# A change to a kernel

A Trainium2 kernel in Tile. Each change is traced through the code before it is run; then its result is given, and at the end why.

## The inputs

From the reference program:

~~~python
kernel_name = 'mk_flamingo_gated_d2_seqx_r4_ec4d10'
~~~

The reference program's inputs, by name, type and shape:

~~~text
x: float32 [4, 1024, 256]
ctx_1024: float32 [4, 77, 256]
mask_BxSxS2_bk0: bool [4, 1024, 77]
mask_1x1xSxS2_bk0: bool [1, 1, 1024, 77]
g_xattn: float32 [2]
g_ffn: float32 [2]
L0_xattn_Wq: float32 [256, 256]
L0_xattn_Wk: float32 [256, 256]
L0_xattn_Wv: float32 [256, 256]
L0_ffn_A: float32 [6, 100, 16]
L0_ffn_B: float32 [6, 16, 256]
L0_ffn_w_gate: float32 [256, 6]
L0_ffn_wt_w: float32 [256, 256]
L0_ffn_wt_b: float32 [256]
L0_ffn_wd_w: float32 [256, 256]
L0_ffn_wd_b: float32 [256]
L0_ffn_scale: float32 [1]
L1_xattn_Wv: float32 [16, 16]
L1_xattn_Wk: float32 [16, 16]
L1_xattn_Wq: float32 [16, 16]
L1_xattn_Wo: float32 [256, 256]
L1_xattn_bo: float32 [256]
L1_ffn_g_info: float32 [12, 2, 256]
L1_ffn_W_qkv: float32 [256, 768]
L1_ffn_W_proj: float32 [256, 256]
L1_ffn_b_proj: float32 [256]
~~~

## The kernel

This version passes the check below. Parts that the changes do not touch are left out, as marked.

~~~python
import math
from contextlib import ExitStack
import concourse.bass as bass
import concourse.tile as tile
from concourse import bass_isa, mybir
from concourse._compat import with_exitstack
from concourse.masks import make_identity
F32 = mybir.dt.float32
U8 = mybir.dt.uint8
BF16 = mybir.dt.bfloat16
AF = mybir.ActivationFunctionType
ALU = mybir.AluOpType
AX = mybir.AxisListType
PSUM = bass.MemoryType.PSUM
P = 128
B, S, C, S2 = 4, 1024, 256, 77
T = S // P
H, D, G, J = 16, 16, 4, 4
E, L = 6, 100
REG = 5
NQ = S + REG
CH = 512
LEAD = 12
EPS = 1e-5
ORDERED = ("PE", "DVE", "Activation", "Pool")
BIG = 2.0**100
EXP_ZERO = math.log(2.0**-126)
LOG_EPS = math.log(2.0**-23)
def bc(ap, axis, n):
    ap = ap.unsqueeze(axis)
    shape = list(ap.shape)
    shape[axis] = n
    return ap.to_broadcast(shape)
def drain(gen):
    for _ in gen:
        pass
class Plan:
    GAP = 200
    def __init__(self):
        self.work, self.size = [], {}
    def add(self, run, weights, after=(), take=(), give=()):
        self.work.append((run, weights, [a for a in after if a is not None], take, give))
        return len(self.work) - 1
    def run(self):
        n = len(self.work)
        end, where = [0] * n, [None] * n
# ... lines 47 to 49 left out
        for i, (_, _, after, _, give) in enumerate(self.work):
# ... lines 51 to 57 left out
        now = {}
        for _ in range(n):
            best = None
            for i in ready:
                _, weights, after, take, _ = self.work[i]
                at = 0
                for name in take:
                    if len(ring[name]) >= self.size[name]:
# ... lines 66 to 68 left out
                        at = max(at, freed[key])
# ... lines 70 to 95 left out
def block_kernel(ctx: ExitStack, tc: tile.TileContext, t_in: dict, out: bass.AP):
    nc = tc.nc
    pe, ve, se, gp = nc.tensor, nc.vector, nc.scalar, nc.gpsimd
    keep = ctx.enter_context(tc.tile_pool(name="keep", bufs=1))
    X = [keep.tile([P, T, C], F32, name=f"x{b}", tag=f"x{b}") for b in range(B)]
    XT = keep.tile([P, 2, B * S], F32, name="xt_last", tag="xt_last")
# ... lines 102 to 113 left out
    ident = keep.tile([P, P], F32, name="ident", tag="ident")
    make_identity(nc, ident)
    ones = keep.tile([2, P], F32, name="ones", tag="ones")
# ... lines 117 to 122 left out
    tg = keep.tile([P, 4], F32, name="tg", tag="tg")
    se.activation(tg, gates, AF.Tanh)
    w_qkv = keep.tile([P, 2, 3, C], F32, name="w_qkv", tag="w_qkv")
# ... lines 126 to 131 left out
    w_proj = keep.tile([P, 2, C], F32, name="w_proj", tag="w_proj")
# ... lines 133 to 146 left out
    val = keep.tile([P, B * T], F32, name="val", tag="val")
    gp.tensor_copy(val.rearrange("p (b t) -> p b t", t=T), bc(valid, 1, B))
    off = keep.tile([P, B * T], F32, name="off", tag="off")
# ... lines 150 to 156 left out
    ss_all = keep.tile([P, B * T, H], F32, name="ss_all", tag="ss_all")
    dot_all = keep.tile([P, B * T, H], F32, name="dot_all", tag="dot_all")
    with ExitStack() as abc:
        wts = abc.enter_context(tc.tile_pool(name="wts", bufs=1))
# ... lines 161 to 184 left out
        scale = load(wts, "moe_scale", [P, 1], lambda a: a.partition_broadcast(P))
# ... lines 186 to 219 left out
        ps = bank("ps_bt", [P, 2, P])
# ... lines 221 to 224 left out
        ps = bank("ps_bwt", [P, 2, P])
# ... lines 226 to 232 left out
        ps = bank("ps_wall", [P, C])
# ... lines 234 to 239 left out
        ps = bank("ps_av0", [L, P])
# ... lines 241 to 247 left out
        ps = bank("ps_g", [P, P])
        pe.matmul(ps, wk1, wq1, start=True, stop=True)
# ... lines 250 to 282 left out
        ve.tensor_tensor(qgn, qgn, bc(nrm, 2, D), ALU.mult)
        ve.tensor_scalar_mul(qgn, qgn, 1.0 / H)
        w_sim = wts.tile([P, 2, C + H], F32, name="w_sim", tag="w_sim")
        for c in range(2):
            w_c = w_qkv[:, c, 0, :].rearrange("p (h d) -> p h d", d=D)
            ve.tensor_copy(w_sim[:, c, 0:C], w_qkv[:, c, 0, :])
            ve.tensor_tensor(sq, w_c, qgn, ALU.mult)
            ve.tensor_reduce(w_sim[:, c, C : C + H], sq, AX.X, ALU.add)
        setup.close()
        tmp = abc.enter_context(tc.tile_pool(name="tmp", bufs=2))
# ... lines 293 to 296 left out
        plan = Plan()
        plan.size = {
            "bank": 4, "wide": 2, "xn": 4, "xnp": 3, "two": 2, "w": 2, "z": 2, "rows": 2,
            "p1": 3, "pt": 2, "o1": 2, "sq": 1, "s0": 1, "v0n": 1,
# ... lines 301 to 303 left out
        def copy(e, dst, src):
            (se.copy if e == ACT else ve.tensor_copy)(dst, src)
        def scaled(e, dst, src, by):
            if e == ACT:
                se.activation(dst, src, AF.Copy, scale=by)
            else:
                ve.tensor_scalar(dst, src, by, None, ALU.mult)
        def times(e, dst, a, b_):
            (gp if e == POOL else ve).tensor_tensor(dst, a, b_, ALU.mult)
# ... lines 313 to 325 left out
        nm2_all, den2_all = stat("nm2_all", [NTL, H]), stat("den2_all", [NTL, H])
        nm0_all, den0_all = stat("nm0_all", [B]), stat("den0_all", [B])
        def layer_norm(n, b, m, after, reads=(), keep_xn=None):
            q, xb, t0 = b * T + 2 * m, X[b], 2 * m
# ... lines 330 to 339 left out
            def shifts(_):
                ve.scalar_tensor_tensor(shift, mv[:, :, 0], -1.0, rstd, ALU.mult, ALU.mult)
            def norm(e):
                to = got["xn"] = (
                    tmp.tile([P, 2, C], F32, name="xn", tag="xn", bufs=plan.size["xn"])
                    if keep_xn
                    else tmp.tile([P, 2, C], F32, name="xnp", tag="xnp", bufs=plan.size["xnp"])
                )
                for i in range(2):
                    src = xb[:, t0 + i, :]
                    if e == ACT:
                        se.activation(
                            to[:, i, :], src, AF.Identity, bias=shift[:, i : i + 1], scale=rstd[:, i : i + 1]
                        )
                    else:
                        ve.tensor_scalar(
                            to[:, i, :], src, mv[:, i, 0:1], rstd[:, i : i + 1], ALU.subtract, ALU.mult
                        )
            def turn(_):
                ps = got["ps"] = bank("ps_xt", [P, 2, 2 * P])
                for i in range(2):
                    for c in range(2):
                        pe.transpose(ps[:, c, i * P : i * P + P], got["xn"][:, i, c * P : c * P + P], ident)
            def out_(e):
                at = b * S + t0 * P
                copy(e, XT[:, :, at : at + 2 * P], got["ps"])
# ... lines 366 to 373 left out
        def first_layer(b):
            xb, xt = X[b], XT[:, :, b * S : b * S + S]
# ... lines 376 to 378 left out
            halves = []
            for h in range(2):
                def score(_, h=h):
                    if h not in got and "s" not in got:
                        got["s"] = tmp.tile([S2, S], F32, name="s0", tag="s0", bufs=1)
# ... lines 384 to 394 left out
                i1 = plan.add(
                    score,
                    {PE: 1770},
                    xts[2 * h : 2 * h + 2] + (halves[-1:] if h else []),
# ... lines 399 to 402 left out
                halves.append(plan.add(out_, both(585, 685), [i1], give=[("bank", i1)]))
            def mask(_):
                ve.copy_predicated(got["s"], mask0[:, b, :], tiny.to_broadcast([S2, S]))
                ve.tensor_reduce(nmax, got["s"], AX.X, ALU.max, negate=True)
            def exps(_):
                se.activation(got["s"], got["s"], AF.Exp, bias=nmax, accum_out=den)
            def value(_):
                ve.reciprocal(den, den)
                v = got["v"] = tmp.tile([S2, C], F32, name="v0n", tag="v0n", bufs=1)
                ve.tensor_scalar(v, v0[:, b, :], den, tg[:S2, 0:1], ALU.mult, ALU.mult)
            i2 = plan.add(mask, {DVE: 2600}, halves)
            i3 = plan.add(exps, {ACT: 1150}, [i2])
            i4 = plan.add(value, {DVE: 600}, [i3], take=["v0n"])
            done = []
            for m in range(T // 2):
# ... lines 418 to 422 left out
                def add_(_, m=m):
                    x2 = xb[:, 2 * m : 2 * m + 2, :]
                    ve.tensor_tensor(x2, x2, got["o", m], ALU.add)
                i5 = plan.add(weigh0, {PE: 900}, [i4], take=["bank"], give=[("s0", s_at), ("v0n", i4)])
                done.append(plan.add(add_, {DVE: 690}, [i5], give=[("bank", i5)]))
            return done, xts, halves
        def experts(b, g, after, reads):
            xb, xt = X[b], XT[:, :, b * S + g * N : b * S + g * N + N]
# ... lines 431 to 435 left out
            def ranks(_):
                two = act.tile([P, 2, N], F32, name="two", tag="two", bufs=plan.size["two"])
                got["xbt"], got["own"] = two[:, 0, :], two[:, 1, :]
# ... lines 439 to 441 left out
            def ranks_out(e):
                copy(e, got["xbt"], got["ps"])
            def gates_(_):
                ps = got["psg"] = bank("ps_g", [P, GT, E])
                for i in range(GT):
                    pe.transpose(ps[:, i, :], got["xbt"][0:E, i * P : i * P + P], ident[0:E, 0:E])
            def first_of(_):
                ps = got["psg"]
                ve.tensor_reduce(top, ps, AX.X, ALU.max)
                ve.tensor_tensor(pick, ps, bc(top, 2, E), ALU.is_equal)
                ve.tensor_tensor(pick, pick, bc(first, 1, GT), ALU.mult)
                ve.tensor_reduce(top, pick, AX.X, ALU.max)
                ve.tensor_tensor(pick, pick, bc(top, 2, E), ALU.is_equal)
            def spread(_):
                r = got["rows"] = rows_of[rows_taken[0] % plan.size["rows"]]
                rows_taken[0] += 1
                gp.tensor_copy(
                    r[:, :, 32:P].rearrange("p t (e r) -> p t e r", e=E), bc(pick, 3, 16)
                )
            def own_turn(_):
                ps = got["pso"] = bank("ps_own", [P, GT, P])
                for i in range(GT):
                    pe.transpose(ps[:, i, :], got["rows"][:, i, :], ident)
            def own_out(e):
                copy(e, got["own"], got["pso"].rearrange("p t n -> p (t n)"))
            def keep_own(e):
                times(e, got["xbt"], got["xbt"], got["own"])
            def logits(_):
# ... lines 470 to 472 left out
                w = act.tile([P, 2, N], F32, name="w", tag="w", bufs=plan.size["w"])
                got["a"] = w[:, 0, 0 : GT * L].rearrange("p (t l) -> p t l", l=L)
                got["at"], got["um"] = w[0:L, 1, :], w[:, 0, :]
            def greatest_(_):
                ve.tensor_reduce(nmax, got["psl"], AX.X, ALU.max, negate=True)
            def exps(_):
                for i in range(GT):
                    se.activation(
# ... lines 481 to 486 left out
            def inverse(_):
                ve.reciprocal(den, den)
            def normal(e):
                times(e, got["a"], got["a"], bc(den, 2, L))
            def a_turn(_):
                ps = got["psa"] = bank("ps_at", [L, GT, P])
                for i in range(GT):
                    pe.transpose(ps[:, i, :], got["a"][:, i, :], ident)
            def a_out(e):
                copy(e, got["at"], got["psa"].rearrange("l t n -> l (t n)"))
            def back(_):
                ps = got["psu"] = bank("ps_u", [P, N])
                pe.matmul(ps, a_val, got["at"], start=True, stop=True)
            def back_out(_):
                times(DVE, got["um"], got["psu"], got["own"])
# ... lines 502 to 519 left out
            for m in range(GT // 2):
                def outputs(_, m=m):
                    y = got["y", m] = bank("ps_y", [P, 2, C])
                    for i in range(2):
                        tok = slice((2 * m + i) * P, (2 * m + i + 1) * P)
                        for c in range(2):
                            pe.matmul(y[:, i, :], xt[:, c, tok], wd_t[:, c, :], start=c == 0, stop=False)
                        pe.matmul(y[:, i, :], got["um"][:, tok], w_all, start=False, stop=True)
                    got["z", m] = tmp.tile([P, 2, C], F32, name="z", tag="z", bufs=plan.size["z"])
                def z_out(e, m=m):
                    scaled(e, got["z", m], got["y", m], scale)
                def floor(_, m=m):
                    z = got["z", m]
                    low = tmp.tile([P, 2, C], U8, name="low", tag="low", bufs=2)
                    ve.tensor_scalar(low, z, EXP_ZERO, None, ALU.is_lt)
                    ve.copy_predicated(z, low, bc(log_eps.to_broadcast([P, C]), 1, 2))
# ... lines 536 to 538 left out
                def add_(_, m=m):
                    x2 = xb[:, t0 + 2 * m : t0 + 2 * m + 2, :]
                    ve.scalar_tensor_tensor(x2, got["z", m], tg[:, 2:3], x2, ALU.mult, ALU.add)
# ... lines 542 to 548 left out
        def by_heads(b, m, after, reads):
            xb = X[b]
            n4, xt_at, _ = layer_norm(2, b, m, [after], reads)
            def bias_out(_):
                x2 = xb[:, 2 * m : 2 * m + 2, :]
                gp.tensor_tensor(x2, x2, bc(bo, 1, 2), ALU.add)
            biased_at = plan.add(bias_out, {POOL: 1270}, [n4])
            users, done = [], []
            for t in (2 * m, 2 * m + 1):
                q, at = b * T + t, b * S + t * P
                xt = XT[:, :, at : at + P]
                nmax, den = nm2_all[:, q, :], den2_all[:, q, :]
                got = {}
                halves = []
                for c in range(2):
                    def score(_, c=c, t=t, xt=xt, got=got):
                        if c == 0:
                            got["p"] = act.tile([P, H, S2], F32, name="p1", tag="p1", bufs=plan.size["p1"])
                        ps = got[c] = ps2.tile([P, 2, 512], F32, name="ps_e", tag="wide")
                        for r in range(2):
                            pe.matmul(
                                ps[:, r, 0 : J * S2], ident_h, bc(bias1[:, t, :], 1, J), start=True, stop=False
# ... lines 571 to 579 left out
                    def greatest_(_, c=c, got=got, nmax=nmax):
                        ve.tensor_reduce(
                            nmax[:, 8 * c : 8 * c + 8].rearrange("p (r j) -> p r j", r=2),
                            got[c][:, :, 0 : J * S2].rearrange("p r (j k) -> p r j k", k=S2),
                            AX.X,
# ... lines 585 to 587 left out
                    def exps(_, c=c, got=got, nmax=nmax, den=den):
                        for i in range(2 * J):
                            r, j = divmod(i, J)
                            h = 8 * c + i
                            se.activation(
# ... lines 593 to 607 left out
                    halves.append(plan.add(exps, {ACT: 2450}, [i2], give=[("wide", i1)]))
                    users.append(i1)
                def inverse(_, den=den):
                    ve.reciprocal(den, den)
                def normal(e, got=got, den=den):
                    times(e, got["p"], got["p"], bc(den, 2, S2))
                i3 = plan.add(inverse, {DVE: 240}, halves)
                i4 = plan.add(normal, {POOL: 2250}, [i3])
                turned = []
                for g in range(G):
                    def turn(_, g=g, got=got):
                        if g == 0:
                            got["pt"] = act.tile([S2, H, P], F32, name="pt", tag="pt", bufs=plan.size["pt"])
                        ps = got["t", g] = bank("ps_pt", [S2, J, P])
                        for j in range(J):
                            pe.transpose(ps[:, j, :], got["p"][:, J * g + j, :], ident)
                    def turn_out(e, g=g, got=got):
                        copy(e, got["pt"][:, J * g : J * g + J, :], got["t", g])
                    i5 = plan.add(
# ... lines 627 to 629 left out
                        take=["bank"] if g else ["bank", "pt"],
# ... lines 631 to 635 left out
                def weigh1(_, got=got):
                    ps = got["o_ps"] = bank("ps_av", [P, 2, P])
                    for e in range(2):
                        for i in range(2):
                            for j in range(J):
                                h = 8 * e + 2 * j + i
                                pe.matmul(
                                    ps[32 * j : 32 * j + 32, e, :],
                                    v1[:, b, h, :],
                                    got["pt"][:, h, :],
# ... lines 646 to 648 left out
                    got["o"] = tmp.tile([P, 2, P], F32, name="o1", tag="o1", bufs=plan.size["o1"])
                def weigh_out(e, got=got):
                    copy(e, got["o"], got["o_ps"])
# ... lines 652 to 655 left out
                def add_(_, t=t, got=got):
                    x1 = xb[:, t, :]
                    ve.scalar_tensor_tensor(x1, got["y"], tg[:, 1:2], x1, ALU.mult, ALU.add)
                i6 = plan.add(weigh1, {PE: 1100}, turned, take=["bank", "o1"], give=[("pt", pt_at)])
# ... lines 660 to 664 left out
            q, at = b * T + 2 * m, b * S + 2 * m * P
            def queries(_):
                ps = got["q"] = ps2.tile([P, 2, 512], F32, name="ps_q", tag="wide")
                for i in range(2):
                    for c in range(2):
                        pe.matmul(
                            ps[:, i, 0 : C + H],
                            XT[:, c, at + i * P : at + i * P + P],
# ... lines 673 to 676 left out
                got["sq"] = tmp.tile([P, 2, C], F32, name="sq", tag="sq", bufs=plan.size["sq"])
            def square(_):
                se.activation(got["sq"], got["q"][:, :, 0:C], AF.Square)
            def dots(_):
                ve.tensor_copy(dot_all[:, q : q + 2, :], got["q"][:, :, C : C + H])
            def sums_(_):
                ve.tensor_reduce(
                    ss_all[:, q : q + 2, :].rearrange("p t h -> p (t h)"),
                    got["sq"].rearrange("p i (h d) -> p (i h) d", d=D),
                    AX.X,
                    ALU.add,
                )
            i1 = plan.add(queries, {PE: 2000}, [xt_at], take=["wide", "sq"])
            i2 = plan.add(square, {ACT: 600}, [i1], give=[("wide", i1)])
            i3 = plan.add(dots, {DVE: 190}, [i1], give=[("wide", i1)])
            i4 = plan.add(sums_, {DVE: 690}, [i2], give=[("sq", i1)])
            for i in range(2):
                def power(_, i=i):
                    ss = ss_all[:, q + i, :]
                    gp.tensor_tensor(ss, ss, mhalf.to_broadcast([P, H]), ALU.pow)
                plan.add(power, {POOL: 2720}, [i4])
        for b in range(B):
            done, _, reads = first_layer(b)
            for g in range(2):
                done2, users = experts(b, g, done, reads)
                for i in range(2):
                    by_heads(b, 2 * g + i, done2[i], users)
        ctx.enter_context(tc.manual_schedule(engines={getattr(mybir.EngineType, e) for e in ORDERED}))
        with tc.manual_schedule():
            plan.run()
# ... lines 707 to 714 stand in the diff
    KT = [last.tile([P, S], F32, name=f"kt{i}", tag=f"kt{i}") for i in range(SLOTS)]
# ... lines 716 to 745 stand in the diff
            for k in range(3):
# ... lines 747 to 830 stand in the diff
        gp.affine_select(
            by_group, by_group, [[32, G], [REG, J], [0, D]], ALU.is_ge, 0.0, base=REG - 1, channel_multiplier=-1
        )
        by_group = half5.rearrange("p (g j) r -> p g j r", g=G)
        gp.affine_select(
# ... lines 836 to 856 stand in the diff
        for h in range(2):
            ps = rbank("ps_rs", [P, CH])
            for g in range(G):
                pe.matmul(
                    ps[32 * g : 32 * g + 32, :],
                    qr[:, g, :],
                    KT[(b * G + g) % SLOTS][:, h * CH : h * CH + CH],
                    start=True,
                    stop=True,
                )
# ... lines 867 to 880 stand in the diff
                t = t4 * T // 2 + i
# ... lines 882 to 904 stand in the diff
        yield
    greatest = {}
    def maxima(u, k, js):
        t, h = divmod(k, 2)
        c, i = divmod(t, T // 2)
        if i == 0 and (u, c) not in greatest:
            greatest[u, c] = work.tile([P, J, T // 2, 2], F32, name="nm")
        nm = greatest[u, c]
        for j in js:
            r = slice(32 * j, 32 * j + 32)
            ps = rbank("ps_m", [P, CH])
            pe.matmul(
                ps, QT[u % SLOTS][r, t * P : t * P + P], KT[u % SLOTS][r, h * CH : h * CH + CH], start=True, stop=True
            )
            ve.tensor_reduce(nm[:, j, i, h : h + 1], ps, AX.X, ALU.max, negate=True)
    def maxima_end(u, c):
        n = T // 2
        nm = greatest.pop((u, c))
        least = work.tile([P, J, n], F32, name="nm1")
        ve.tensor_tensor(least, nm[:, :, :, 0], nm[:, :, :, 1], ALU.min)
        yield
        ps = rbank("ps_n", [J * n, P])
        pe.transpose(ps, least.rearrange("p j t -> p (j t)"), ident)
        nmt = work.tile([J * n, P], F32, name="nmt")
        ve.tensor_copy(nmt, ps)
        nc.sync.dma_start(out=QT[u % SLOTS][0:P:32, c * CH : c * CH + CH], in_=nmt)
        yield
    outs, sums = {}, {}
    def scores(u, ch, t, js, p):
        for j in js:
            r = slice(32 * j, 32 * j + 32)
            ps = rbank("sc", [P, CH])
            pe.matmul(
                ps, KT[u % SLOTS][r, t * P : t * P + P], QT[u % SLOTS][r, ch * CH : ch * CH + CH], start=True, stop=True
            )
# ... lines 940 to 962 stand in the diff
            sums[b] = work.tile([P, P], F32, name="sums")
        nc.sync.dma_start(out=sums[b][J * T * g : J * T * (g + 1), :], in_=o[0:P:32, :])
        for j in range(J):
            h = g * J + j
            at = h % 8 * D
            nc.sync.dma_start(out=outs[b][at : at + D, h // 8, :], in_=o[32 * j + 1 : 32 * j + 1 + D, :])
    def finish(b):
# ... lines 970 to 994 stand in the diff
        e, rows = g // 2, slice(64 * (g % 2), 64 * (g % 2) + 64)
        o, part = outs[b], sums[b][32 * g : 32 * g + 32, :]
        ve.reciprocal(part, part)
# ... lines 998 to 1005 stand in the diff
        gp.tensor_tensor(both, both, reg_out[b][rows, e, :], ALU.add)
        if g == G - 2:
            rest = slice(64, P)
            gp.memset(o[rest, e, :], 0.0)
            gp.tensor_copy(o[rest, e, 0:REG], reg_out[b][rest, e, :])
# ... lines 1011 to 1020 stand in the diff
        ps = rbank("ps_t", [P, n, P])
        for i in range(n):
            pe.transpose(ps[:, i, :], raw[NU - 1][:, c * CH + i * P : c * CH + i * P + P], ident)
        by_head = ps.rearrange("p i (j r) -> p i j r", r=2 * D)
        rs = work.tile([P, n, J], F32, name="rs")
        ve.reciprocal(rs, by_head[:, :, :, 0])
        if c == 0:
            ve.tensor_scalar_mul(rs[0:REG, 0, :], rs[0:REG, 0, :], 0.5)
        on = work.tile([P, n, P], F32, name="on", bufs=1)
        ve.tensor_tensor(
            on.rearrange("p i (j r) -> p i j r", r=2 * D), by_head, bc(rs, 3, 2 * D), ALU.mult
        )
        yield
        ps = rbank("ps_b", [P, n, P])
        for i in range(n):
            pe.transpose(ps[:, i, :], on[:, i, :], ident)
        se.copy(dst[:, c * CH : c * CH + C], ps[:, 0:2, :])
        (ve.tensor_copy if c else se.copy)(dst[:, c * CH + C : c * CH + CH], ps[:, 2:4, :])
        yield
    def first_part(t):
        ps = rbank("ps_o", [P, C])
        pe.matmul(ps, outs[B - 1][:, 1, t * P : t * P + P], w_proj[:, 1, :], start=True, stop=False)
        return ps
    def last_part(t, ps, o):
        b = B - 1
        pe.matmul(ps, o[:, t * P : t * P + P], w_pad, start=False, stop=True)
        x = X[b]
        ve.scalar_tensor_tensor(x[:, t, :], ps, tg[:, 3:4], x[:, t, :], ALU.mult, ALU.add)
        if t < T - 2 and t % 2:
            nc.sync.dma_start(
                out=out[b, (t - 1) * P : (t + 1) * P].rearrange("(t p) c -> p t c", p=P),
                in_=x[:, t - 1 : t + 1, :],
            )
        if t >= T - 2:
            (nc.scalar if t % 2 else nc.sync).dma_start(out=out[b, t * P : t * P + P], in_=x[:, t, :])
# ... lines 1056 to 1085 stand in the diff
            plan([at - 5, at - 4], maxima_end(u, c))
    end = 16 * NU
    last_o = last.tile([P, S], F32, name="last_o", tag="last_o")
    halves = [divided(c, last_o) for c in range(2)]
    before = None
    for k in range(-LEAD, end + 1):
        now = None
        um, km = divmod(k + LEAD, 16)
        attends = 0 <= k < end
        if attends:
# ... lines 1096 to 1123 stand in the diff
    assert not extra
    half = T // 2
    last_part(0, first_part(0), last_o)
    next(halves[1])
    for t in (1, 2):
        last_part(t, first_part(t), last_o)
    next(halves[1])
    last_part(3, first_part(3), last_o)
    begun = [first_part(t) for t in range(half, T)]
    for t in range(half, T):
        last_part(t, begun[t - half], last_o)
def _constants(np):
    p = np.arange(P)
    valid = np.ones((P, T), np.float32)
    valid[:REG, 0] = 0.0
    gather = np.zeros((P, G, H), np.float32)
    spread = np.zeros((H, G, P), np.float32)
    for g in range(G):
        for j in range(J):
            gather[32 * j, g, J * g + j] = 1.0
            spread[J * g + j, g, 32 * j : 32 * j + 32] = 1.0
    return {
        "valid": valid,
# ... lines 1147 to 1152 left out
def _by_head(np, w):
    out = np.zeros((H, 2 * D, C), w.dtype)
    out[:, D:, :] = w.reshape(H, D, C)
    return out.reshape(G, J * 2 * D, C)
def _laid_out(np, i):
    return {
# ... lines 1159 to 1181 left out
        "w_qkv": i["L1_ffn_W_qkv"].reshape(C, 3, G, J * D).transpose(0, 2, 1, 3).reshape(C, G, 3 * J * D),
        "w_proj": _by_head(np, i["L1_ffn_W_proj"]),
        "b_proj": i["L1_ffn_b_proj"].reshape(1, C),
    }
def kernel(**inputs):
# ... lines 1187 to 1197 left out
    out = nc.dram_tensor("out_0", (B, S, C), F32, kind="ExternalOutput").ap()
# ... lines 1199 to 1202 left out
~~~

## The check

Each version is built for the chip and then run in the instruction-level simulator with its race detector on. The run must end, and the outputs must be finite and agree with the reference within bounds. A version can fail by a data race, a semaphore race, a deadlock, NaN or inf, wrong values, a read of memory that it has not written, or a refusal by the build. The simulator fills memory that was never written with NaN and refuses most reads of bytes that still belong to an earlier tile. Tile gives a tile its slot at its first write; tiles of one tag take their slots in the order in which the code first writes them, while other ready work may be reordered; a deadlock over slots is found when the kernel is built. The race detector takes semaphore waits and drains, with what follows from them, as order. Queue order serves between TensorE's matmuls and transposes, except in the row-tile case below; on another engine it does not order a compute instruction's write after an earlier compute instruction's read, whatever the distance. It also counts as data races, when nothing orders them, two engines on one PSUM bank and 32-partition quadrant, reads included; two matmuls from different row tiles of one tiling mode into one bank and quadrant; and two Pool instructions in which different Q7 cores both read or both write the same 16 partitions, the cores being counted from each operand's start partition. A wait on an engine's compute instruction covers its earlier compute instructions. Most reads of SBUF or PSUM bytes last written under another tensor's name are refused, padding included.

## Change 1, to the kernel above

~~~diff
--- before.py
+++ after.py
@@ -707,8 +707,7 @@
     last = ctx.enter_context(tc.tile_pool(name="last", bufs=1))
     work = ctx.enter_context(tc.tile_pool(name="work", bufs=2))
     dram = ctx.enter_context(tc.tile_pool(name="dram", bufs=1, space=bass.MemoryType.DRAM))
-    ps_r = ctx.enter_context(tc.tile_pool(name="ps_r", bufs=7, space=PSUM))
-    ps_a = ctx.enter_context(tc.tile_pool(name="ps_a", bufs=1, space=PSUM))
+    ps_r = ctx.enter_context(tc.tile_pool(name="ps_r", bufs=8, space=PSUM))
     def rbank(name, shape):
         return ps_r.tile(shape, F32, name=name, tag="rbank")
     NT, NU, SLOTS = B * T, B * G, 4
@@ -716,30 +715,29 @@
     QT = [last.tile([P, S], F32, name=f"qt{i}", tag=f"qt{i}") for i in range(SLOTS)]
     V = [last.tile([P, T, H, D + 1], F32, name=f"v{i}", tag=f"v{i}") for i in range(2)]
     QR = [last.tile([P, G, 2 * D], F32, name=f"qr{i}", tag=f"qr{i}") for i in range(2)]
-    av = ps_a.tile([P, CH], F32, name="av", tag="av")
     cls_d = dram.tile([2, 3, B * S], F32, name="cls_d", tag="cls_d")
     rinv_d = [dram.tile([H, S], F32, name=f"rinv_d{b}", tag=f"rinv_d{b}") for b in range(B)]
     def project(b, e, s, queue=nc.sync):
         flat = work.tile([P, S], F32, name="flat", bufs=2)
-        for n in range(0, S, C):
-            ps = rbank("ps_qk", [P, C])
+        for n in range(0, S, CH):
+            ps = rbank("ps_qk", [P, CH])
             for c in range(2):
                 pe.matmul(
                     ps,
                     w_qkv[:, c, s, e * P : e * P + P],
-                    XT[:, c, b * S + n : b * S + n + C],
+                    XT[:, c, b * S + n : b * S + n + CH],
                     start=c == 0,
                     stop=c == 1,
                 )
-            se.copy(flat[:, n : n + C], ps)
-            if n < S - C:
+            se.copy(flat[:, n : n + CH], ps)
+            if n + CH < S:
                 yield
         for gl in range(2):
             dst = (KT if s else QT)[(b * G + 2 * e + gl) % SLOTS]
             for j in range(J):
                 at = (gl * J + j) * D
                 queue.dma_start(out=dst[32 * j + D : 32 * j + 2 * D, :], in_=flat[at : at + D, :])
-        yield
+            yield
     def classes(u, queues=(nc.sync, nc.sync)):
         b = u // G
         for s, dst in enumerate((QT[u % SLOTS], KT[u % SLOTS])):
@@ -747,84 +745,91 @@
                 if k or s == 0 and u >= SLOTS:
                     queues[s].dma_start(out=dst[k:P:32, :], in_=bc(cls_d[s, k, b * S : b * S + S], 0, J))
     def values(b):
-        for t in range(T):
-            ps = rbank("ps_v", [P, C])
-            at = b * S + t * P
-            for c in range(2):
-                pe.matmul(ps, XT[:, c, at : at + P], w_qkv[:, c, 2, :], start=c == 0, stop=c == 1)
-            se.copy(V[b % 2][:, t, :, 1 : 1 + D], ps.rearrange("p (h d) -> p h d", d=D))
+        for t in range(0, T, 2):
+            ps = rbank("ps_v", [P, 2, C])
+            for i in range(2):
+                at = b * S + (t + i) * P
+                for c in range(2):
+                    pe.matmul(ps[:, i, :], XT[:, c, at : at + P], w_qkv[:, c, 2, :], start=c == 0, stop=c == 1)
+            se.copy(V[b % 2][:, t : t + 2, :, 1 : 1 + D], ps.rearrange("p i (h d) -> p i h d", d=D))
             yield
-    for i in range(2):
-        ve.memset(KT[i], 1.0)
-        ve.memset(QT[i], 0.0)
-    ve.memset(av, 0.0)
-    gp.memset(V[0][:, :, :, 0], 1.0)
-    rows3 = last.tile([NT, 2, 3, P], F32, name="rows3", tag="rows3")
-    gp.memset(rows3[:, 0, 0, :], 0.0)
-    gp.memset(rows3[:, 1, 0, :], 1.0)
-    drain(project(0, 0, 1, nc.scalar))
-    drain(project(0, 0, 0))
-    ve.tensor_tensor(dot_all, dot_all, ss_all, ALU.mult)
-    sim = last.tile([P, NT], F32, name="sim", tag="sim")
-    ve.tensor_reduce(sim, dot_all, AX.X, ALU.add)
-    ends = last.tile([P, 2], F32, name="ends", tag="ends")
-    cand = last.tile([P, 2, NT], F32, name="cand", tag="cand")
-    ve.tensor_tensor(cand[:, 0], sim, off, ALU.add)
-    ve.tensor_tensor(cand[:, 1], off, sim, ALU.subtract)
-    ve.tensor_reduce(ends, cand, AX.X, ALU.max)
-    value = values(0)
-    ps = rbank("ps_e", [2, P])
-    pe.transpose(ps, ends, ident)
-    next(value)
-    end2 = last.tile([2, 1], F32, name="end2", tag="end2")
-    ve.tensor_reduce(end2, ps, AX.X, ALU.max)
-    diag = last.tile([2, 2], F32, name="diag", tag="diag")
-    ve.tensor_scalar(diag, ident[0:2, 0:2], end2, None, ALU.mult)
-    ps = rbank("ps_far", [P, 2])
-    pe.matmul(ps, ones, diag, start=True, stop=True)
-    far = last.tile([P, 2], F32, name="far", tag="far")
-    ve.tensor_copy(far, ps)
-    span = last.tile([P, 1], F32, name="span", tag="span")
-    ve.tensor_tensor(span, far[:, 0:1], far[:, 1:2], ALU.add)
-    ve.reciprocal(span, span)
-    ve.tensor_scalar(sim, sim, far[:, 1:2], span, ALU.add, ALU.mult)
-    pos = last.tile([P, NT], F32, name="pos", tag="pos")
-    ve.scalar_tensor_tensor(pos, sim, 0.9, val, ALU.is_gt, ALU.mult)
-    neg = last.tile([P, NT], F32, name="neg", tag="neg")
-    ve.tensor_tensor(neg, val, pos, ALU.subtract)
-    next(value)
-    ps = rbank("ps_c", [NT, 2, P])
-    pe.transpose(ps[:, 0, :], pos, ident)
-    pe.transpose(ps[:, 1, :], neg, ident)
-    ve.tensor_scalar(rows3[:, 0, 1, :], ps[:, 1, :], -1.0, 1.0, ALU.mult, ALU.add)
-    se.activation(rows3[:, 1, 1, :], ps[:, 1, :], AF.Copy, scale=-BIG)
-    ve.tensor_copy(rows3[:, 0, 2, :], ps[:, 1, :])
-    se.activation(rows3[:, 1, 2, :], ps[:, 0, :], AF.Copy, scale=-BIG)
-    for s, queue in enumerate((nc.sync, nc.scalar)):
-        queue.dma_start(out=cls_d[s].rearrange("k (t n) -> t k n", n=P), in_=rows3[:, s])
-    classes(0, (nc.sync, nc.scalar))
-    drain(value)
-    for i in range(2, SLOTS):
-        gp.memset(KT[i], 1.0)
-        gp.memset(QT[i], 0.0)
-    gp.memset(V[1][:, :, :, 0], 1.0)
-    for i in range(2):
-        gp.memset(QR[i], 0.0)
-    rmul = last.tile([P, 1], F32, name="rmul", tag="rmul")
-    radd = last.tile([P, 1], F32, name="radd", tag="radd")
-    own = last.tile([P, H, D], F32, name="own", tag="own")
-    half5 = last.tile([P, H, REG], F32, name="half5", tag="half5")
+    with tc.manual_schedule(engines={mybir.EngineType.SP}):
+        for i in range(2):
+            ve.memset(KT[i], 1.0)
+            ve.memset(QT[i], 0.0)
+        gp.memset(V[0][:, :, :, 0], 1.0)
+        rows3 = last.tile([NT, 2, 3, P], F32, name="rows3", tag="rows3")
+        gp.memset(rows3[:, 0, 0, :], 0.0)
+        gp.memset(rows3[:, 1, 0, :], 1.0)
+        keys, queries = project(0, 0, 1, nc.scalar), project(0, 0, 0)
+        for gen in (keys, keys, queries, queries):
+            next(gen)
+        ve.tensor_tensor(dot_all, dot_all, ss_all, ALU.mult)
+        sim = last.tile([P, NT], F32, name="sim", tag="sim")
+        ve.tensor_reduce(sim, dot_all, AX.X, ALU.add)
+        ends = last.tile([P, 2], F32, name="ends", tag="ends")
+        cand = last.tile([P, 2, NT], F32, name="cand", tag="cand")
+        ve.tensor_tensor(cand[:, 0], sim, off, ALU.add)
+        ve.tensor_tensor(cand[:, 1], off, sim, ALU.subtract)
+        ve.tensor_reduce(ends, cand, AX.X, ALU.max)
+        value = values(0)
+        ps = rbank("ps_e", [2, P])
+        pe.transpose(ps, ends, ident)
+        next(value)
+        end2 = last.tile([2, 1], F32, name="end2", tag="end2")
+        ve.tensor_reduce(end2, ps, AX.X, ALU.max)
+        diag = last.tile([2, 2], F32, name="diag", tag="diag")
+        ve.tensor_scalar(diag, ident[0:2, 0:2], end2, None, ALU.mult)
+        ps = rbank("ps_far", [P, 2])
+        pe.matmul(ps, ones, diag, start=True, stop=True)
+        far = last.tile([P, 2], F32, name="far", tag="far")
+        ve.tensor_copy(far, ps)
+        span = last.tile([P, 1], F32, name="span", tag="span")
+        ve.tensor_tensor(span, far[:, 0:1], far[:, 1:2], ALU.add)
+        ve.reciprocal(span, span)
+        ve.tensor_scalar(sim, sim, far[:, 1:2], span, ALU.add, ALU.mult)
+        pos = last.tile([P, NT], F32, name="pos", tag="pos")
+        ve.scalar_tensor_tensor(pos, sim, 0.9, val, ALU.is_gt, ALU.mult)
+        neg = last.tile([P, NT], F32, name="neg", tag="neg")
+        ve.tensor_tensor(neg, val, pos, ALU.subtract)
+        next(value)
+        ps = rbank("ps_c", [NT, 2, P])
+        pe.transpose(ps[:, 0, :], pos, ident)
+        pe.transpose(ps[:, 1, :], neg, ident)
+        ve.tensor_scalar(rows3[:, 0, 1, :], ps[:, 1, :], -1.0, 1.0, ALU.mult, ALU.add)
+        se.activation(rows3[:, 1, 1, :], ps[:, 1, :], AF.Copy, scale=-BIG)
+        ve.tensor_copy(rows3[:, 0, 2, :], ps[:, 1, :])
+        se.activation(rows3[:, 1, 2, :], ps[:, 0, :], AF.Copy, scale=-BIG)
+        for s, queue in enumerate((nc.sync, nc.scalar)):
+            queue.dma_start(out=cls_d[s].rearrange("k (t n) -> t k n", n=P), in_=rows3[:, s])
+        classes(0, (nc.sync, nc.scalar))
+        drain(value)
+        drain(keys)
+        drain(queries)
+        classes(1)
+        for i in range(2, SLOTS):
+            gp.memset(KT[i], 1.0)
+            gp.memset(QT[i], 0.0)
+        gp.memset(V[1][:, :, :, 0], 1.0)
+        for i in range(2):
+            gp.memset(QR[i], 0.0)
+    rmul = last.tile([P, J, REG], F32, name="rmul", tag="rmul")
+    radd = last.tile([P, J, REG], F32, name="radd", tag="radd")
+    own = last.tile([P, J, D], F32, name="own", tag="own")
     half = last.tile([P, REG], F32, name="half", tag="half")
     def constants():
-        gp.memset(rmul, 1.0)
+        gp.memset(rmul, 0.0)
         gp.memset(radd, 0.0)
         for j in range(J):
-            gp.memset(rmul[32 * j : 32 * j + 3, :], 0.0)
-            gp.memset(radd[32 * j : 32 * j + 3, :], 1.0)
-            gp.memset(radd[32 * j : 32 * j + 2, :], 0.0)
-        gp.memset(own, 1.0)
+            gp.memset(rmul[32 * j : 32 * j + 32, j, :], 1.0)
+            gp.memset(rmul[32 * j : 32 * j + 3, j, :], 0.0)
+            gp.memset(radd[32 * j : 32 * j + 3, j, :], 1.0)
+            gp.memset(radd[32 * j : 32 * j + 2, j, :], 0.0)
+        own16 = work.tile([P, H, D], F32, name="own16", tag="rinv", bufs=1)
+        half5 = work.tile([P, H, REG], F32, name="half5", tag="pt_r", bufs=1)
+        gp.memset(own16, 1.0)
         gp.memset(half5, 0.5)
-        by_group = own.rearrange("p (g j) d -> p g j d", g=G)
+        by_group = own16.rearrange("p (g j) d -> p g j d", g=G)
         gp.affine_select(
             by_group, by_group, [[-32, G], [-REG, J], [0, D]], ALU.is_ge, 0.0, base=0, channel_multiplier=1
         )
@@ -836,21 +841,15 @@
             by_group, by_group, [[-32, G], [-REG, J], [-1, REG]], ALU.is_equal, 0.0, base=0, channel_multiplier=1
         )
         ve.tensor_reduce(half, half5.rearrange("p h r -> p r h"), AX.X, ALU.add)
+        ve.tensor_reduce(own, own16.rearrange("p (g j) d -> p j d g", g=G), AX.X, ALU.add)
         yield
     reg_out = {}
     def registers(b):
         qr = QR[b % 2]
         for g in range(G):
-            for j in range(J):
-                r = slice(32 * j, 32 * j + 32)
-                gp.tensor_scalar(
-                    qr[r, g, j * REG : j * REG + REG],
-                    QT[(b * G + g) % SLOTS][r, 0:REG],
-                    rmul[r],
-                    radd[r],
-                    ALU.mult,
-                    ALU.add,
-                )
+            q = qr[:, g, 0 : J * REG].rearrange("p (j r) -> p j r", r=REG)
+            gp.tensor_tensor(q, bc(QT[(b * G + g) % SLOTS][:, 0:REG], 1, J), rmul, ALU.mult)
+            gp.tensor_tensor(q, q, radd, ALU.add)
         yield
         nm = work.tile([P, 2], F32, name="nm_r")
         sc = []
@@ -867,14 +866,14 @@
             ve.tensor_reduce(nm[:, h : h + 1], ps, AX.X, ALU.max, negate=True)
             sc.append(ps)
         ve.tensor_tensor(nm[:, 0:1], nm[:, 0:1], nm[:, 1:2], ALU.min)
-        p = work.tile([P, S], F32, name="p_r", bufs=1)
+        p = work.tile([P, S], F32, name="p_r", tag="rinv", bufs=1)
         den = work.tile([P, 2], F32, name="den_r")
         for h in range(2):
             se.activation(p[:, h * CH : h * CH + CH], sc[h], AF.Exp, bias=nm[:, 0:1], accum_out=den[:, h : h + 1])
         yield
         ve.tensor_tensor(den[:, 0:1], den[:, 0:1], den[:, 1:2], ALU.add)
         ve.reciprocal(den[:, 0:1], den[:, 0:1])
-        pt = work.tile([P, T, P], F32, name="pt_r", bufs=1)
+        pt = work.tile([P, T, P], F32, name="pt_r", tag="pt_r", bufs=1)
         for t4 in range(2):
             ps = rbank("ps_rt", [P, T // 2, P])
             for i in range(T // 2):
@@ -882,23 +881,36 @@
                 pe.transpose(ps[:, i, :], p[:, t * P : t * P + P], ident)
             se.copy(pt[:, t4 * T // 2 : (t4 + 1) * T // 2, :], ps)
             yield
-        ps = rbank("ps_ra", [P, H, D])
+        ps = rbank("ps_ra", [P, J, D])
         for t in range(T):
-            pe.matmul(ps, pt[:, t, :], V[b % 2][:, t, :, 1 : 1 + D], start=t == 0, stop=t == T - 1)
-        mine = work.tile([P, H, D], F32, name="mine_r", bufs=1)
+            for g in range(G):
+                r = slice(32 * g, 32 * g + 32)
+                pe.matmul(
+                    ps[r],
+                    pt[:, t, r],
+                    V[b % 2][:, t, g * J : g * J + J, 1 : 1 + D],
+                    start=t == 0,
+                    stop=t == T - 1,
+                )
+        mine = work.tile([P, J, D], F32, name="mine_r", bufs=1)
         ve.scalar_tensor_tensor(
-            mine.rearrange("p h d -> p (h d)"),
-            ps.rearrange("p h d -> p (h d)"),
+            mine.rearrange("p j d -> p (j d)"),
+            ps.rearrange("p j d -> p (j d)"),
             den[:, 0:1],
-            own.rearrange("p h d -> p (h d)"),
+            own.rearrange("p j d -> p (j d)"),
             ALU.mult,
             ALU.mult,
         )
         yield
         ps = rbank("ps_ro", [P, 2, REG])
-        for e in range(2):
+        for g in range(G):
+            r, at = slice(32 * g, 32 * g + 32), 64 * (g % 2)
             pe.matmul(
-                ps[:, e, :], mine[:, 8 * e : 8 * e + 8, :].rearrange("p h d -> p (h d)"), half, start=True, stop=True
+                ps[at : at + 64, g // 2, :],
+                mine[r].rearrange("p j d -> p (j d)"),
+                half[r],
+                start=True,
+                stop=True,
             )
         reg_out[b] = work.tile([P, 2, REG], F32, name="o_r")
         ve.tensor_copy(reg_out[b], ps)
@@ -940,23 +952,30 @@
             p[j] = work.tile([P, CH], F32, name="p", bufs=8)
             se.activation(p[j], ps, AF.Exp)
     raw = {}
-    def weigh(u, ch, t, p):
+    def weigh(u, ch, t, p, spare):
         b, g = divmod(u, G)
+        ps = rbank("av", [P, CH])
         for j in range(J):
-            pe.matmul(
-                av[32 * j : 32 * j + D + 1, :], V[b % 2][:, t, g * J + j, :], p[j], start=t == 0, stop=t == T - 1
-            )
-        if t < T - 1:
-            return
-        if ch == 0:
+            pe.matmul(ps[32 * j : 32 * j + D + 1, :], V[b % 2][:, t, g * J + j, :], p[j], start=True, stop=True)
+        if (ch, t) == (0, 0):
             raw[u] = work.tile([P, S], F32, name="raw")
         o = raw[u]
-        if (u, ch) == (NU - 1, 1):
-            se.copy(o[:, CH : CH + C], av[:, 0:C])
-            ve.tensor_copy(o[:, CH + C : S], av[:, C:CH])
+        to = o[:, ch * CH : ch * CH + CH]
+        if spare:
+            halves = 2 if (u, ch, t) == (NU - 1, 1, T - 1) else 1
+            for h in range(halves):
+                n = slice(h * CH // halves, (h + 1) * CH // halves)
+                if t == 0:
+                    ve.tensor_copy(to[:, n], ps[:, n])
+                else:
+                    ve.tensor_tensor(to[:, n], to[:, n], ps[:, n], ALU.add)
+        elif t == 0:
+            se.copy(to, ps)
         else:
-            ve.tensor_copy(o[:, ch * CH : ch * CH + CH], av)
-        if ch == 0 or u == NU - 1:
+            part = work.tile([P, CH], F32, name="part", bufs=3)
+            se.copy(part, ps)
+            gp.tensor_tensor(to, to, part, ALU.add)
+        if (ch, t) != (1, T - 1) or u == NU - 1:
             return
         if g == 0:
             outs[b] = work.tile([P, 2, S], F32, name="o")
@@ -970,25 +989,27 @@
         o = outs.pop(b)
         ve.reciprocal(sums[b], sums[b])
         nc.sync.dma_start(out=rinv_d[b].rearrange("h (t n) -> (h t) n", n=P), in_=sums[b])
-        for e in range(2):
-            rinv = work.tile([P, S], F32, name="rinv", bufs=1)
-            nc.sync.dma_start(out=rinv, in_=bc(rinv_d[b][8 * e : 8 * e + 8], 1, D))
-            gp.tensor_tensor(o[:, e, :], o[:, e, :], rinv, ALU.mult)
+        rinv = work.tile([P, S], F32, name="rinv", tag="rinv", bufs=1)
+        nc.sync.dma_start(out=rinv, in_=bc(rinv_d[b][0:8], 1, D))
+        yield
+        gp.tensor_tensor(o[:, 0, :], o[:, 0, :], rinv, ALU.mult)
+        rinv = work.tile([P, S], F32, name="rinv", tag="rinv", bufs=1)
+        nc.sync.dma_start(out=rinv, in_=bc(rinv_d[b][8:H], 1, D))
+        yield
+        gp.tensor_tensor(o[:, 1, :], o[:, 1, :], rinv, ALU.mult)
         both = o[:, :, 0:REG]
         gp.tensor_scalar(both, both, 0.5, None, ALU.mult)
         gp.tensor_tensor(both, both, reg_out.pop(b), ALU.add)
         yield
-        for t in range(T):
-            ps = rbank("ps_o", [P, C])
-            for e in range(2):
-                pe.matmul(ps, o[:, e, t * P : t * P + P], w_proj[:, e, :], start=e == 0, stop=e == 1)
-            x = X[b]
-            ve.scalar_tensor_tensor(x[:, t, :], ps, tg[:, 3:4], x[:, t, :], ALU.mult, ALU.add)
-            if t % 2:
-                nc.sync.dma_start(
-                    out=out[b, (t - 1) * P : (t + 1) * P].rearrange("(t p) c -> p t c", p=P),
-                    in_=x[:, t - 1 : t + 1, :],
-                )
+        for t in range(0, T, 2):
+            ps = rbank("ps_o", [P, 2, C])
+            for i in range(2):
+                for e in range(2):
+                    at = (t + i) * P
+                    pe.matmul(ps[:, i, :], o[:, e, at : at + P], w_proj[:, e, :], start=e == 0, stop=e == 1)
+            x2 = X[b][:, t : t + 2, :]
+            ve.scalar_tensor_tensor(x2, ps, tg[:, 3:4], x2, ALU.mult, ALU.add)
+            nc.sync.dma_start(out=out[b, t * P : t * P + 2 * P].rearrange("(t p) c -> p t c", p=P), in_=x2)
             yield
     def finish_unit(g):
         b = B - 1
@@ -998,8 +1019,9 @@
         nc.sync.dma_start(
             out=rinv_d[b][J * g : J * g + J].rearrange("h (t n) -> (h t) n", n=P), in_=part
         )
-        rinv = work.tile([P, S], F32, name="rinv", bufs=1)
+        rinv = work.tile([P, S], F32, name="rinv", tag="rinv", bufs=1)
         nc.sync.dma_start(out=rinv[rows], in_=bc(rinv_d[b][J * g : J * g + J], 1, D))
+        yield
         gp.tensor_tensor(o[rows, e, :], o[rows, e, :], rinv[rows], ALU.mult)
         both = o[rows, e, 0:REG]
         gp.tensor_scalar(both, both, 0.5, None, ALU.mult)
@@ -1011,10 +1033,13 @@
         yield
     def first_heads():
         x, o = X[B - 1], outs[B - 1]
-        for t in range(T):
-            ps = rbank("ps_o", [P, C])
-            pe.matmul(ps, o[:, 0, t * P : t * P + P], w_proj[:, 0, :], start=True, stop=True)
-            ve.scalar_tensor_tensor(x[:, t, :], ps, tg[:, 3:4], x[:, t, :], ALU.mult, ALU.add)
+        for t in range(0, T, 2):
+            ps = rbank("ps_o", [P, 2, C])
+            for i in range(2):
+                at = (t + i) * P
+                pe.matmul(ps[:, i, :], o[:, 0, at : at + P], w_proj[:, 0, :], start=True, stop=True)
+            x2 = x[:, t : t + 2, :]
+            ve.scalar_tensor_tensor(x2, ps, tg[:, 3:4], x2, ALU.mult, ALU.add)
             yield
     def divided(c, dst):
         n = CH // P
@@ -1056,30 +1081,34 @@
     def biased(b):
         gp.tensor_tensor(X[b], X[b], bc(b_proj, 1, T), ALU.add)
         yield
-    def classes2(u, n=2):
-        for i in range(n):
+    def classes2(u):
+        for i in range(2):
             classes(u + i)
         yield
     extra = {}
     def plan(steps, gen):
         for k in steps:
             extra.setdefault(k, []).append(gen)
-    plan([-12], classes2(1, 1))
     plan([-6], constants())
     for b in range(B):
         k = 64 * b
         if b:
-            plan([k - 30, k - 29, k - 27, k - 26], project(b, 0, 1))
-            plan([k - 25, k - 23, k - 22, k - 21], project(b, 0, 0))
-            plan([k - 20], classes2(b * G))
-            plan([k - 19, k - 18, k - 17, k - 15, k - 14, k - 13, k - 11, k - 10], values(b))
-        plan([k + 1, k + 2, k + 3, k + 5] if b else range(-12, -8), project(b, 1, 1))
-        plan([k + 6, k + 7, k + 9, k + 10] if b else range(-8, -4), project(b, 1, 0))
-        plan([k + 11 if b else -4], classes2(b * G + 2))
-        plan([k + 13, k + 15, k + 18, k + 19, k + 21, k + 22], registers(b))
-        plan([k + 22], biased(b))
+            plan([k - 31, k - 29, k - 28], project(b, 0, 1))
+            plan([k - 27, k - 25, k - 24], project(b, 0, 0))
+            plan([k - 23], classes2(b * G))
+            plan([k - 21, k - 19, k - 17, k - 15], values(b))
+        plan([k + 1, k + 3, k + 4] if b else [-12, -10, -9], project(b, 1, 1))
+        plan([k + 5, k + 7, k + 8] if b else [-8, -6, -5], project(b, 1, 0))
+        plan([k + 9 if b else -4], classes2(b * G + 2))
+        plan([k + 16, k + 18, k + 21, k + 22, k + 24, k + 26], registers(b))
+        plan([k + 29], biased(b))
         if b < B - 1:
-            plan([k + 72, k + 87, k + 89, k + 90, k + 91, k + 93, k + 94, k + 95, k + 97], finish(b))
+            plan([k + 69, k + 74, k + 79, k + 81, k + 83, k + 87, k + 89], finish(b))
+        else:
+            plan([k + 19, k + 27], finish_unit(0))
+            plan([k + 35, k + 39], finish_unit(1))
+            plan([k + 43, k + 45, k + 47, k + 49], first_heads())
+            plan([k + 51, k + 55], finish_unit(2))
     for u in range(NU):
         for c in range(2):
             at = 16 * u + 8 * c
@@ -1096,28 +1125,17 @@
             u, i = divmod(k, 16)
             ch, t = divmod(i, T)
             now = (u, ch, t, {})
-        if k == end - 40:
-            plan([k], finish_unit(0))
-        if k == end - 28:
-            plan([k], finish_unit(1))
-        if k == end - 20:
-            plan([end - 20, end - 19, end - 18, end - 17, end - 15, end - 14, end - 13, end - 12], first_heads())
-        if k == end - 13:
-            plan([k], finish_unit(2))
         if k == end - 6:
             plan([end - 6, end - 4], halves[0])
         if um < NU:
-            for js, ms in (((0, 1), (2, 3)), ((2, 3), (0, 1))):
-                for j, m in zip(js, ms):
-                    if attends:
-                        scores(*now[:3], [j], now[3])
-                    maxima(um, km, [m])
-                if js[0] == 0 and before is not None:
-                    weigh(*before)
-        else:
-            if attends:
-                scores(*now[:3], range(J), now[3])
-            weigh(*before)
+            for j in range(J):
+                if attends:
+                    scores(*now[:3], [j], now[3])
+                maxima(um, km, [(j + 2) % J])
+        elif attends:
+            scores(*now[:3], range(J), now[3])
+        if before is not None:
+            weigh(*before, um >= NU)
         before = now
         for gen in extra.pop(k, []):
             next(gen, None)
~~~

### Trace

1. The hunks, in order.
- Pools: `ps_r` goes from 7 to 8 banks; `ps_a` and its tile `av` are removed.
- `project`: PSUM tile [P, CH] instead of [P, C], yields moved.
- `values`: two tiles per bank, [P, 2, C].
- Opening block: wrapped in `manual_schedule` for SP; `ve.memset(av, 0.0)` removed; the DMAs of `keys` and `queries` come after `classes(0)`; `classes(1)` moves in; `rmul`, `radd` become [P, J, REG], `own` [P, J, D].
- `constants`: `own16` on tag `rinv`, `half5` on tag `pt_r`; `own` is a reduce over g.
- `registers`: `qr` by two Pool ops over 128 partitions; `p_r` on tag `rinv`; `ps_ra` per column quadrant; `ps_ro` by four matmuls with `mine[r]`, `half[r]`.
- `weigh`: a fresh `rbank("av")` per call, `start=True, stop=True`, summed into `raw` through VectorE or ScalarE plus Pool; new tile `part`.
- `finish`, `finish_unit`, `first_heads`: more yields, paired tiles.
- Schedule: new step lists; `weigh` after all four `scores`.

2. PSUM space and shapes. `ps_r` at 8 slots of one bank takes 8 × 2 KiB = 16 KiB per partition, all of PSUM, and the earlier PSUM pools close with `abc` before line 707. [P, CH] and [P, 2, C] are 512 fp32, one bank each. In `values`, `ps[:, 0, :]` finishes its group (c = 0, 1) before `ps[:, 1, :]` starts, so the second `start` clears only bits of a finished sum. The same order holds for `ps_o` in `finish`. These shapes fit.

3. Opening block. `project` yields after n = 0 (0 + 512 < 1024), then runs n = 512 and the DMAs of gl = 0 before the second yield. So `keys, keys` writes `KT[0]` rows 16 to 31 of each quadrant, `queries, queries` writes `QT[0]`, and the two `drain` calls write slot 1. Both `flat` tiles are live at once and `bufs=2` holds them. `classes(1)` writes `QT[1]`, `KT[1]` rows 1 and 2 after the memsets of slots 0 and 1. `project(0, 1, …)` targets slots 2 and 3, which are memset inside the block before step -12. Every read of `KT`/`QT` has a writer.

4. Shared tags with one slot. `own16` and `half5` are written at step -6 and read by the two reduces in the same step. For `rinv`, b = 0: `p_r` lives from step 18 to 22. `finish(0)` writes at 69, reads and rewrites at 74, reads at 79. `registers(1)` writes `p_r` at 64 + 18 = 82. For b = 3 (k = 192): `finish(2)` ends its use at 128 + 79 = 207, and `p_r` is written at 210 and read at 213 and 214. `finish_unit(0)` writes `rinv` at 211, between these. Does that close a cycle? The DMA on SP waits for the release of `p_r`, which needs the transposes of steps 213 and 214. Those queue on TensorE behind `scores`, `maxima` and `weigh` of steps 211 to 213. `maxima_end(u, c)` issues an SP DMA into `QT`; with SP possibly blocked, a later `scores` could wait, but by its plan, `at = 16*u + 8*c`, steps at - 5 and at - 4, that is a DMA at step 212 for at = 216, read by `scores` from step 216, after the transposes. No cycle follows from the printed lines.

5. `qr` and `ps_ra`. `rmul[:, j, :]` is 1 on rows 32j+3 to 32j+31 and 0 elsewhere, `radd` is 1 on row 32j+2, which reproduces the block form. In `ps_ra`, g writes partitions 32g to 32g+31 with `pt[:, t, r]` over all 128 contraction rows. The Trainium skill, PSUM — Partial Sum Buffer, states that a first matmul clears bits only on the quadrants it writes and that groups in different quadrants of one bank are independent, so the four interleaved groups sum correctly.

6. `ps_ro`. Operands start at partition 32g, so each g is a different row tile with K = 32. Output: g = 0 goes to `ps[0:64, 0, :]`, g = 1 to `ps[64:128, 0, :]`, g = 2 to `ps[0:64, 1, :]`, g = 3 to `ps[64:128, 1, :]`. The tile is 40 bytes per partition, one bank. So g = 0 (rows 0 to 31) and g = 2 (rows 64 to 95) both write quadrants 0 and 1 of that bank, and g = 1 and g = 3 both write quadrants 2 and 3. The same skill page says that different row tiles cannot access one bank at the same time and that software must synchronise them. The four matmuls stand back to back with disjoint outputs and only queue order between them. This is a data race by the check's terms, and it is reached on the sixth `next` of `registers(0)`, step 26.

7. `weigh`: who writes the bytes that the evacuation reads? The matmuls write `ps[32*j : 32*j + D + 1, :]`, that is rows 0 to 16, 32 to 48, 64 to 80, 96 to 112. Rows 17 to 31 of each quadrant are not written. The reads are `se.copy(to, ps)`, `se.copy(part, ps)` and `ve.tensor_copy(to[:, n], ps[:, n])`, all over 128 partitions. In the passing version `ve.memset(av, 0.0)` wrote those rows once under the name `av`, and `av` kept its own bank. The change removes the memset and takes `av` from the ring `rbank`, and no line writes the 60 remaining rows of the new tile.

8. First trip of `weigh`. At k = 0, `now = (0, 0, 0, {})` and `before` is None. At k = 1, `weigh(0, 0, 0, p, False)` runs, since um = (1 + 12) // 16 = 0 < 16. It takes the branch `elif t == 0: se.copy(to, ps)`. By then steps -12 to 1 have cycled four `ps_m` tiles per step, plus `ps_qk`, `ps_n` and `sc`, through the 8 slots, and `ps_m` and `sc` write [P, 512] whole. Rows 17 to 31 of the slot therefore hold bytes last written under `ps_m`, `sc` or `ps_qk`. The check refuses most reads of bytes last written under another tensor's name, padding included. This read happens on every schedule.

9. Order of the two faults. The copy of step 1 frees the `av` slot and feeds `raw[0]`. The `ps_ro` matmuls are issued at step 26, behind some 25 steps of TensorE work of about nine banks each in eight slots, and the activations of `scores` that free the later `sc` tiles stand behind that copy in the written order of Activation. The copy executes first.

10. The rest, briefly. SBUF gains `part`, 3 × 2 KiB = 6 KiB, and loses `p_r` as a tag of its own (4 KiB) and about 1 KiB of `own` and `half5`; net growth is near 1 KiB and the total cannot be formed. Pool's add reads `part` and `raw`, both SBUF from partition 0, which is legal. `finish` has 3 + 4 = 7 yields for 7 steps; `project` has 3 for 3; `finish_unit(0)` at 211 follows the last `weigh` of u = 12 at step 208.

11. Weighing. Two faults are found: the read of unwritten PSUM rows in `weigh` at step 1, certain, and the row-tile collision in `ps_ro` at step 26. A build refusal on space or a slot deadlock on `rinv` would come earlier, but neither follows from the printed lines. The forecast is that the run stops at the first `se.copy(to, ps)` with a read of bytes belonging to an earlier tile.

Verdict before the run: it reads memory that it has not written, or goes out of bounds (chance of passing: 2 in 100).

### Result

The version read memory that it had not written, or went out of bounds.

~~~text
RuntimeError: Attempt to read data for psum tensor av_5287 (id: 524) accessed memory that's potentially conflicting with
  - sc_5259 (line 712, id: 516)
~~~

## Trying a fix

Steps 7 and 8 found it: `av_5287` (id 524) is read over 128 partitions while its slot still holds bytes of `sc_5259` (id 516, `rbank` at line 712). `ve.memset(ps, 0.0)` must write each tile first; the `ps_ro` collision of step 6 gets one bank per `e`.

~~~diff
--- before.py
+++ after.py
@@ -903,16 +903,18 @@
         )
         yield
-        ps = rbank("ps_ro", [P, 2, REG])
-        for g in range(G):
-            r, at = slice(32 * g, 32 * g + 32), 64 * (g % 2)
-            pe.matmul(
-                ps[at : at + 64, g // 2, :],
-                mine[r].rearrange("p j d -> p (j d)"),
-                half[r],
-                start=True,
-                stop=True,
-            )
         reg_out[b] = work.tile([P, 2, REG], F32, name="o_r")
-        ve.tensor_copy(reg_out[b], ps)
+        for e in range(2):
+            ps = rbank("ps_ro", [P, REG])
+            for i in range(2):
+                g = 2 * e + i
+                r, at = slice(32 * g, 32 * g + 32), 64 * i
+                pe.matmul(
+                    ps[at : at + 64, :],
+                    mine[r].rearrange("p j d -> p (j d)"),
+                    half[r],
+                    start=True,
+                    stop=True,
+                )
+            ve.tensor_copy(reg_out[b][:, e, :], ps)
         yield
     greatest = {}
@@ -956,4 +958,5 @@
         b, g = divmod(u, G)
         ps = rbank("av", [P, CH])
+        ve.memset(ps, 0.0)
         for j in range(J):
             pe.matmul(ps[32 * j : 32 * j + D + 1, :], V[b % 2][:, t, g * J + j, :], p[j], start=True, stop=True)
~~~

Every byte of an `av` tile is now written under its own name, and rows 17 to 31 of each quadrant add zeros to `raw`, as in the passing version. Each `ps_ro` bank takes two row tiles on disjoint quadrants. The ring keeps 8 slots, with one more claim per `registers`; SBUF is unchanged. The build had already passed, but a later race that the first fault hid remains possible. A pass is likelier. Chance of passing: 77 in 100.

The patched version passed the check.

The run confirms that the zeroed tile ends the refused read; it was not run on a chip. The patch cures the fault. It adds a wait: the `av` matmuls of each call come after a VectorE memset of all 128 partitions, though only 60 lack a writer. In the passing version the zeros reached `raw` by a copy, not by an add. "must write each tile first" is too strong: by the printed lines, limiting every copy and add of `weigh` to the 17 written rows per quadrant, with `raw[NU - 1]` zeroed once, would also avoid the refused read. That form was not run. No run tested the `ps_ro` hunk alone.

## Why change 1 failed

The rule comes from the check: most reads of bytes last written under another tensor's name are refused, padding included. Before the change, `ve.memset(av, 0.0)` and the private pool `ps_a` protected those rows. Harm on a chip is not settled: the DMAs out of `raw` take only rows 0 to 16 of each quadrant, but the last unit carries all rows to `w_pad`, whose values are not printed.

The trace in hindsight. Steps 7 and 8 decided it; `sc` is one of step 8's candidates.

Step 1 is false in "the DMAs of `keys` and `queries` come after `classes(0)`": only those of gl = 1 do, as step 3 counts. Its "more yields" holds at run time only for `finish_unit` (1 to 2): `finish` goes from 9 yields to 7 and `first_heads` from 8 to 4. Step 7's list of reads leaves out a fourth, `ve.tensor_tensor(to[:, n], to[:, n], ps[:, n], ALU.add)`, which also spans 128 partitions. Step 10 is false in "net growth is near 1 KiB": `mine_r` also shrinks by 768 bytes, leaving about 0.3 KiB.

Step 2 rested on left-out lines for the earlier PSUM pools. The failing version built, which settles the doubts on space and on a `rinv` slot deadlock.

Step 6's `ps_ro` collision never came to a run: the first fault stopped the failing version before it, and the patched version gives g = 0 and g = 2, and likewise g = 1 and g = 3, different banks.

To carry over. When a PSUM tile that was cleared once in its own bank moves into a shared ring, compare the partitions its matmuls write with the partitions its evacuation reads, because the clearing write no longer covers the gap.
